# A change to a kernel

A Trainium2 kernel in Tile for eight cores. Each change is traced through the code before it is run; then its result is given, and at the end why.

## The inputs

From the reference program:

~~~python
kernel_name = 'mk_conv_seq_d1_conv_nchw512_d5b107'
_drawn_inputs = setup_float32
def setup_float32(seed: int = 0):
    np.random.seed(seed)
    _w = jnp.asarray
    def _rec_inputs():
        import jax
        import jax.numpy as jnp
        _gk = jax.random.key(0)
        x = 7.22e-05 + 1 * jax.random.normal(jax.random.fold_in(_gk, 1), (16, 512, 32, 32), jnp.float32)
        return x
    x = _rec_inputs()
    def _L0_conv_setup():
        import jax, jax.numpy as jnp
        import numpy as np
        NUM_HEADS = 8
        NUM_GROUPS = 32
        EPS = 1e-05
        def group_norm(x, scale, bias):
            b, c, t = x.shape
            xg = x.reshape(b, NUM_GROUPS, c // NUM_GROUPS, t)
            mean = xg.mean(axis=(2, 3), keepdims=True)
            var = xg.var(axis=(2, 3), keepdims=True)
            xn = ((xg - mean) * jax.lax.rsqrt(var + EPS)).reshape(b, c, t)
            return xn * scale[None, :, None] + bias[None, :, None]
        key = jax.random.key(0)
        ks = jax.random.split(key, 3)
        b, c, h, w = (16, 512, 32, 32)
        x = jax.random.normal(ks[0], (b, c, h, w), dtype=jnp.float32)
        gn_scale = jnp.ones((c,), jnp.float32)
        gn_bias = jnp.zeros((c,), jnp.float32)
        w_qkv = jax.random.normal(ks[1], (3 * c, c), jnp.float32) * c ** (-0.5)
        b_qkv = jnp.zeros((3 * c,), jnp.float32)
        w_proj = jax.random.normal(ks[2], (c, c), jnp.float32) * c ** (-0.5)
        b_proj = jnp.zeros((c,), jnp.float32)
        return {'x': x, 'gn_scale': gn_scale, 'gn_bias': gn_bias, 'w_qkv': w_qkv, 'b_qkv': b_qkv, 'w_proj': w_proj, 'b_proj': b_proj}
    _L0_conv_all = _L0_conv_setup()
    _L0_conv_in = {k: v for k, v in _L0_conv_all.items() if k in ('gn_scale', 'gn_bias', 'w_qkv', 'b_qkv', 'w_proj', 'b_proj', )}
    del _L0_conv_all
    return {
        "x": x,
        "L0_conv_gn_scale": _L0_conv_in["gn_scale"],
        "L0_conv_gn_bias": _L0_conv_in["gn_bias"],
        "L0_conv_w_qkv": _L0_conv_in["w_qkv"],
        "L0_conv_b_qkv": _L0_conv_in["b_qkv"],
        "L0_conv_w_proj": _L0_conv_in["w_proj"],
        "L0_conv_b_proj": _L0_conv_in["b_proj"],
    }
def setup_float32(seed=0):
    import zlib
    import numpy as np
    out = dict(_drawn_inputs(seed))
    spreads = {'L0_conv_gn_scale': (1.0, 0.545),
     'L0_conv_gn_bias': (0.0, 0.1),
     'L0_conv_b_qkv': (0.0, 0.1),
     'L0_conv_b_proj': (0.0, 0.1)}
    factors = {}
    for name, (base, spread) in spreads.items():
        noise = np.random.default_rng([zlib.crc32(name.encode()), seed]).standard_normal(out[name].shape)
        drawn = base * np.exp(spread * noise) if base else spread * noise
        out[name] = jnp.asarray(drawn.astype(out[name].dtype))
    for name, factor in factors.items():
        out[name] = (out[name] * factor).astype(out[name].dtype)
    return out
def setup_inputs():
    return {k: jnp.asarray(v).astype(jnp.bfloat16) for k, v in setup_float32(0).items()}
~~~

## The kernel

This version passes the check below.

~~~python
import contextlib
import numpy as np
import concourse.bass as bass
from concourse import mybir
from concourse.masks import make_identity
from concourse.replica_groups import get_cc_xor_peer_info
BF = mybir.dt.bfloat16
F32 = mybir.dt.float32
ALU = mybir.AluOpType
ACT = mybir.ActivationFunctionType
ENG = mybir.EngineType
PSUM = bass.MemoryType.PSUM
NCORE = 8
IMG = 2
C = 512
T = 1024
CT = 4
NT = 8
NP = 4
EPS = 1e-5
ARMS = 512
ROUNDS = [(0, 0, 512, False), (0, 512, 512, False), (1, 0, 512, False), (1, 512, 256, True), (1, 768, 256, True)]
LO, HI = slice(0, 64), slice(64, 128)
HALF = (LO, HI)
def input_shard_spec():
    return {"x": (("core_a", "core_b", "hbm"), None, None, None)}
def sync_dep():
    return mybir.DependencyInfo(mybir.DependencyClass.Sync, mybir.DependencyReason.DATA)
def kernel(tc, ins, outs):
    nc = tc.nc
    x = ins["x"].rearrange("b c h w -> b c (h w)")
    wqkv, wproj = ins["L0_conv_w_qkv"], ins["L0_conv_w_proj"]
    out = outs[0].rearrange("b c h w -> b c (h w)")
    grp = np.kron(np.eye(8, dtype=np.float32), np.full((16, 16), 1.0 / 16, np.float32))
    grp_d = nc.inline_tensor(grp, name="grp_c")
    recv = nc.dram_tensor("recv_buf", [NCORE, IMG, C, T], BF)
    with contextlib.ExitStack() as st:
        pool = lambda *a, **k: st.enter_context(tc.tile_pool(*a, **k))
        const = pool(name="const", bufs=1)
        raw = pool(name="raw", bufs=1)
        big = pool(name="big", bufs=1)
        work = pool(name="work", bufs=2)
        ppool = pool(name="pp", bufs=8)
        opool = pool(name="op", bufs=1)
        ps_s = pool(name="ps_s", bufs=2, space=PSUM)
        ps_1 = pool(name="ps_1", bufs=1, space=PSUM)
        recv_sb = {r: opool.tile([128, NCORE - 1, CT, n], BF, name=f"recv_sb{r}")
                   for r, (_, _, n, sb) in enumerate(ROUNDS) if sb}
        cc = st.enter_context(tc.collective(
            replica_groups=[list(range(NCORE))],
            shared_outs=[recv[:, :, :, :]] + [t[:] for t in recv_sb.values()], sems=len(ROUNDS)))
        st.enter_context(tc.manual_schedule(engines={ENG.PE, ENG.Activation, ENG.DVE}))
        def relay(before, after):
            nop = nc.gpsimd.nop()
            tc.add_manual_dep(nop.ins, before.ins.name, sync_dep(), reason="row tiles share a bank")
            tc.add_manual_dep(after.ins, nop.ins.name, sync_dep(), reason="row tiles share a bank")
        x_sb = [big.tile([128, CT, T], BF, name=f"x{i}") for i in range(IMG)]
        xn = [big.tile([128, CT, T], BF, name=f"xn{i}") for i in range(IMG)]
        wq_raw = raw.tile([128, NP, 3, C], BF, name="wq_raw")
        wp_raw = raw.tile([128, CT, C], BF, name="wp_raw")
        ident_f = raw.tile([128, 128], F32, name="ident_f")
        warm = raw.tile([128, 512], BF, name="warm")
        grp_sb = const.tile([128, 128], F32, name="grp")
        gam = const.tile([128, CT], BF, name="gam")
        bet = const.tile([128, CT], BF, name="bet")
        bqk = const.tile([128, 2, NP], BF, name="bqk")
        bv = const.tile([128, 8, 64], BF, name="bv")
        bp = const.tile([128, CT], BF, name="bp")
        xv = [x[i].rearrange("(ct p) t -> p ct t", p=128) for i in range(IMG)]
        wv = wqkv.rearrange("(j two t d) c -> j two d t c", j=NP, two=2, t=3)
        bq_v = ins["L0_conv_b_qkv"].rearrange("(j two t d) -> two d t j", j=NP, two=2, t=3)
        def load_w(j, eng):
            for two in range(2):
                eng.dma_start(out=wq_raw[HALF[two], j], in_=wv[j, two])
        nc.vector.memset(warm[:], 0.0)
        for ct in range(CT):
            nc.sync.dma_start(out=x_sb[0][:, ct, :], in_=xv[0][:, ct, :])
        load_w(0, nc.sync)
        nc.sync.dma_start(out=grp_sb[:], in_=grp_d[:, :])
        load_w(1, nc.sync)
        make_identity(nc, ident_f[:])
        nc.gpsimd.dma_start(out=gam[:], in_=ins["L0_conv_gn_scale"].rearrange("(ct p) -> p ct", p=128))
        nc.gpsimd.dma_start(out=bet[:], in_=ins["L0_conv_gn_bias"].rearrange("(ct p) -> p ct", p=128))
        for two in range(2):
            for t in (1, 0):
                nc.gpsimd.dma_start(out=bqk[HALF[two], t, :], in_=bq_v[two, :, t])
        nc.gpsimd.dma_start(out=bv[:], in_=ins["L0_conv_b_qkv"].rearrange("(o h t d) -> t o h d", o=1, t=3, d=64)[2].to_broadcast([128, 8, 64]))
        load_w(2, nc.sync)
        nc.sync.dma_start(out=x_sb[1][:], in_=xv[1])
        load_w(3, nc.sync)
        nc.sync.dma_start(out=wp_raw[:], in_=wproj.rearrange("(ot p) c -> p ot c", p=128))
        nc.gpsimd.dma_start(out=bp[:], in_=ins["L0_conv_b_proj"].rearrange("(ct p) -> p ct", p=128))
        ident = const.tile([128, 128], BF, name="ident")
        nc.vector.tensor_copy(ident[:], ident_f[:])
        mhalf = const.tile([128, CT], F32, name="mhalf")
        nc.gpsimd.memset(mhalf[:], -0.5)
        wT = big.tile([128, CT, NP, 3, 128], BF, name="wT")
        wpT = big.tile([128, CT, C], BF, name="wpT")
        class Norm:
            def __init__(self, i):
                self.i = i
                self.st = work.tile([128, CT, 2, 6], F32, tag="st", name="st")
                self.mv = work.tile([128, CT, 2], F32, tag="mv", name="mv")
            def stats(self, ct, halves=(0, 1)):
                for hf in halves:
                    nc.vector.bn_stats(self.st[:, ct, hf, :], x_sb[self.i][:, ct, hf * 512:hf * 512 + 512])
            def moments(self, cts):
                for ct in cts:
                    nc.vector.bn_aggr(self.mv[:, ct, :], self.st[:, ct])
                sq = work.tile([128, CT], F32, tag="sq0", name="sq0")
                sl = slice(cts[0], cts[-1] + 1, max(1, cts[-1] - cts[0]) if len(cts) == 2 else 1)
                nc.vector.tensor_tensor(sq[:, sl], self.mv[:, sl, 0], self.mv[:, sl, 0], ALU.mult)
                nc.vector.tensor_tensor(self.mv[:, sl, 1], self.mv[:, sl, 1], sq[:, sl], ALU.add)
            def group(self, psum_tile):
                nc.tensor.matmul(psum_tile, lhsT=grp_sb[:], rhs=self.mv[:].rearrange("p a b -> p (a b)"), start=True, stop=True)
                self.g = work.tile([128, CT, 2], F32, tag="g", name="g")
                nc.vector.tensor_copy(self.g[:].rearrange("p a b -> p (a b)"), psum_tile)
                sq = work.tile([128, CT], F32, tag="sq", name="sq")
                var = work.tile([128, CT], F32, tag="var", name="var")
                nc.vector.tensor_tensor(sq[:], self.g[:, :, 0], self.g[:, :, 0], ALU.mult)
                nc.vector.scalar_tensor_tensor(var[:], self.g[:, :, 1], EPS, sq[:], ALU.add, ALU.subtract)
                self.rstd = work.tile([128, CT], F32, tag="rstd", name="rstd")
                nc.gpsimd.tensor_tensor(self.rstd[:], var[:], mhalf[:], ALU.pow)
            def affine(self):
                self.a = work.tile([128, CT], F32, tag="ga", name="ga")
                nc.vector.tensor_tensor(self.a[:], self.rstd[:], gam[:], ALU.mult)
                self.b = work.tile([128, CT], F32, tag="gb", name="gb")
                nc.vector.tensor_tensor(self.b[:], self.g[:, :, 0], self.a[:], ALU.mult)
                nc.vector.tensor_tensor(self.b[:], bet[:], self.b[:], ALU.subtract)
            def apply(self, ct, act=False):
                i = self.i
                if act:
                    nc.scalar.activation(xn[i][:, ct, :], x_sb[i][:, ct, :], ACT.Identity, bias=self.b[:, ct:ct + 1], scale=self.a[:, ct:ct + 1])
                else:
                    nc.vector.tensor_scalar(xn[i][:, ct, :], x_sb[i][:, ct, :], self.a[:, ct:ct + 1], self.b[:, ct:ct + 1], ALU.mult, ALU.add)
        q = [big.tile([128, NP, T], BF, name=f"q{i}") for i in range(IMG)]
        k = [big.tile([128, NP, T], BF, name=f"k{i}") for i in range(IMG)]
        vT = [big.tile([128, NT, 8, 66], BF, name=f"v{i}") for i in range(IMG)]
        attn = [big.tile([128, NT, 8, 64], BF, name=f"attn{i}") for i in range(IMG)]
        rden = const.tile([128, IMG, NT, 8], F32, name="rden")
        def one_bank(tag, shape, dt=F32, name="bank"):
            return ps_1.tile(shape, dt, tag=tag, name=name)
        def m_pair(shape, dt=F32, tag="m"):
            return [ps_1.tile(shape, dt, tag=f"{tag}{u}", name=f"{tag}{u}_ps") for u in range(2)]
        def warm_up(n):
            ps = one_bank("av1", [128, 512], name="warm_ps")
            for _ in range(n):
                nc.tensor.matmul(ps[:], lhsT=warm[:, 0:128], rhs=warm[:], start=True, stop=True)
        def w_tr_wide(j):
            ps = ps_s.tile([128, 3, CT, 128], BF, tag="s", name="ps_w")
            for t in (1, 0, 2):
                for ct in range(CT):
                    nc.tensor.transpose(ps[:, t, ct, :], wq_raw[:, j, t, ct * 128:ct * 128 + 128], ident[:])
            for t in (1, 0, 2):
                nc.scalar.copy(wT[:, :, j, t, :], ps[:, t])
        def evac_qk(i, typ, j, u, ps, act=False):
            dst = (q, k)[typ][i][:, j, u * 512:u * 512 + 512]
            if act:
                nc.scalar.activation(dst, ps[:], ACT.Identity, bias=bqk[:, typ, j:j + 1])
            else:
                nc.vector.tensor_scalar(dst, ps[:], bqk[:, typ, j:j + 1], None, ALU.add)
        def evac_v(i, j, u, ps):
            nc.vector.tensor_tensor(vT[i][:, 4 * u:4 * u + 4, 2 * j:2 * j + 2, 0:64],
                                    ps[:].rearrange("p s (h d) -> p s h d", d=64),
                                    bv[:, 2 * j:2 * j + 2, :].unsqueeze(1).to_broadcast([128, 4, 2, 64]), ALU.add)
        def qk_full(typ, u, tag, act):
            ps = one_bank(tag, [128, 512])
            for ct in range(CT):
                nc.tensor.matmul(ps[:], lhsT=wT[:, ct, 0, typ, :], rhs=xn[0][:, ct, u * 512:u * 512 + 512], start=ct == 0, stop=ct == CT - 1)
            evac_qk(0, typ, 0, u, ps, act)
        def v_full(u):
            ps = one_bank(f"m{u}", [128, 4, 128])
            for s in range(4):
                for ct in range(CT):
                    nc.tensor.matmul(ps[:, s, :], lhsT=xn[0][:, ct, (4 * u + s) * 128:(4 * u + s) * 128 + 128], rhs=wT[:, ct, 0, 2, :],
                                     start=(s == 0 and ct == 0), stop=(s == 3 and ct == CT - 1), skip_group_check=True)
            evac_v(0, 0, u, ps)
        class Swap:
            def __init__(self, shape, steps, evac, pre=None, tag="m"):
                self.shape, self.steps, self.evac, self.pre, self.tag = shape, steps, evac, pre, tag
                self.ps = None
            def phase(self, ph, part=0, parts=1):
                if ph == 0 and part == 0:
                    self.ps = m_pair(self.shape, tag=self.tag)
                    self.lists = [list(self.steps(u, self.ps[u])) for u in range(2)]
                n = len(self.lists[0])
                mm = None
                for idx in range(n * part // parts, n * (part + 1) // parts):
                    for hf in range(2):
                        u = hf ^ ph
                        o, lhsT, rhs = self.lists[u][idx]
                        mm = nc.tensor.matmul(o, lhsT=lhsT[HALF[hf]], rhs=rhs[HALF[hf]], start=(ph == 0 and idx == 0),
                                              stop=(ph == 1 and idx == n - 1), skip_group_check=True)
                        if ph == 1 and idx == 0 and hf == 0:
                            relay(self.last, mm)
                self.last = mm
                if ph == 1 and part == parts - 1:
                    for u in range(2):
                        self.evac(u, self.ps[u])
        def qk_task(i, typ, j):
            def steps(u, ps):
                for ct in range(CT):
                    yield ps[:], wT[:, ct, j, typ, :], xn[i][:, ct, u * 512:u * 512 + 512]
            return Swap([128, 512], steps, lambda u, ps: evac_qk(i, typ, j, u, ps))
        def v_task(i, j):
            def steps(u, ps):
                for s in range(4):
                    for ct in range(CT):
                        yield ps[:, s, :], xn[i][:, ct, (4 * u + s) * 128:(4 * u + s) * 128 + 128], wT[:, ct, j, 2, :]
            return Swap([128, 4, 128], steps, lambda u, ps: evac_v(i, j, u, ps))
        def tr_task(srcs, dst):
            def run():
                n = len(srcs)
                ps = m_pair([128, n, CT, 64], BF, tag="av")
                for a, src in enumerate(srcs):
                    for ct in range(CT):
                        for u in range(2):
                            nc.tensor.transpose(ps[u][:, a, ct, :], src[HALF[u], ct * 128:ct * 128 + 128], ident[HALF[u], HALF[u]])
                for u in range(2):
                    nc.vector.tensor_copy(dst(u), ps[u][:])
            return run
        def w_task(j):
            return tr_task([wq_raw[:, j, t] for t in range(3)], lambda u: wT[:, :, j, :, HALF[u]].rearrange("p ct t o -> p t ct o"))
        wp_task = tr_task([wp_raw[:, t] for t in range(CT)], lambda u: wpT[:].rearrange("p ct (t o) -> p t ct o", o=128)[:, :, :, HALF[u]])
        stage = {}
        attnT = {}
        pending = []
        def attn_tr(i, a):
            t = work.tile([128, CT, 2, 128], BF, tag="attnT", name="attnT")
            attnT[(i, a)] = t
            srcs = [attn[i][:, 2 * a + b].rearrange("p h d -> p (h d)") for b in range(2)]
            return tr_task(srcs, lambda u: t[:, :, :, HALF[u]].rearrange("p ct b t -> p b ct t"))
        def find_round(i, a):
            r = next(r for r, (ri, c0, n, _) in enumerate(ROUNDS) if ri == i and c0 <= a * 256 < c0 + n)
            if r not in stage:
                stage[r] = opool.tile([128, CT, ROUNDS[r][2]], BF, name=f"stage{r}")
            return r, a * 256 - ROUNDS[r][1]
        def proj_task(i, a):
            def steps(u, ps):
                for o in range(2):
                    for ct in range(CT):
                        yield ps[:, o, :], wpT[:, ct, (2 * u + o) * 128:(2 * u + o) * 128 + 128], attnT[(i, a)][:, ct].rearrange("p b t -> p (b t)")
            def evac(u, ps):
                r, off = find_round(i, a)
                for o in range(2):
                    ot = 2 * u + o
                    nc.vector.scalar_tensor_tensor(stage[r][:, ot, off:off + 256], ps[:, o, :], bp[:, ot:ot + 1],
                                                   x_sb[i][:, ot, a * 256:a * 256 + 256], ALU.add, ALU.add)
                if u == 1 and off + 256 == ROUNDS[r][2]:
                    pending.append(r)
            return Swap([128, 2, 256], steps, evac)
        def send(r):
            i, c0, n, sb = ROUNDS[r]
            nc.sync.dma_start(out=out[i].rearrange("(ot p) t -> p ot t", p=128)[:, :, c0:c0 + n], in_=stage[r][:])
            for arm in tc.SwitchCoreId([ENG.Pool, ENG.SP], n=ARMS):
                me = arm.logical % NCORE
                if me:
                    peer = get_cc_xor_peer_info(arm.logical, me, node_id_4=arm.node_id_4)
                    dst = recv_sb[r][:, me - 1] if sb else recv[me, i].rearrange("(ot p) t -> p ot t", p=128)[:, :, c0:c0 + n]
                    cc.remote_dma(dst, stage[r][:], remote_sem=cc.sems[r], pid=peer.peer_pid,
                                  routing_id=peer.peer_routing_id, dma_engine_mask=peer.peer_dma_mask)
                    continue
                inc = sum(bin(get_cc_xor_peer_info(arm.logical + s, s, node_id_4=arm.node_id_4).peer_dma_mask).count("1")
                          for s in range(1, NCORE))
                if r == 0:
                    cc.wait_entry_barrier(synchronizes=[recv[:, :, :, :]])
                if sb:
                    cc.wait_inc(cc.sems[r], inc, acquire=[recv_sb[r][:]])
                    for s in range(1, NCORE):
                        nc.sync.dma_start(out=out[IMG * s + i].rearrange("(ot p) t -> p ot t", p=128)[:, :, c0:c0 + n],
                                          in_=recv_sb[r][:, s - 1])
                else:
                    src = recv[1:NCORE, i, :, c0:c0 + n]
                    cc.wait_inc(cc.sems[r], inc, acquire=[src])
                    nc.sync.dma_start(out=out.rearrange("(r i) c t -> r i c t", i=IMG)[1:NCORE, i, :, c0:c0 + n], in_=src)
        order = [(0, j, a) for j in range(NP) for a in range(4)]
        order += [(1, j, a) for j in range(NP) for a in range(2)]
        order += [(1, j, a) for a in range(2, 4) for j in range(NP)]
        NG = len(order)
        N = 4 * NG
        P = {}
        AV = {}
        nxt = [0]
        def half(m):
            i, j, a = order[m // 4]
            return i, j, 2 * a + (m % 4) // 2, m % 2
        def s_next():
            m = nxt[0]
            nxt[0] += 1
            if m >= N:
                return
            i, j, tt, h = half(m)
            ps = ps_s.tile([128, 2, 4, 128], F32, tag="s", name="s_ps")
            for s in range(4):
                for u in range(2):
                    nc.tensor.matmul(ps[:, u, s, :], lhsT=k[i][HALF[u], j, (4 * h + s) * 128:(4 * h + s) * 128 + 128],
                                     rhs=q[i][HALF[u], j, tt * 128:tt * 128 + 128], start=s == 0, stop=s == 3, skip_group_check=True)
            P[m] = ppool.tile([128, 2, 4, 128], BF, tag="p", name="p")
            nc.scalar.activation(P[m][:], ps[:], ACT.Exp, scale=0.125)
        def av_run(g, seq):
            for hs, typ in seq:
                m = 4 * g + hs
                i, j, tt, h = half(m)
                mm = None
                for s in range(4):
                    for hf in range(2):
                        u = hf ^ typ
                        mm = nc.tensor.matmul(AV["ps"][u][:, hs // 2, :], lhsT=P[m][HALF[hf], u, s, :],
                                              rhs=vT[i][HALF[hf], 4 * h + s, 2 * j + u, 0:65],
                                              start=(hs == 0 and typ == 0 and s == 0), stop=(hs == 3 and typ == 0 and s == 3),
                                              skip_group_check=True)
                        if s == 0 and hf == 0 and typ != AV["typ"]:
                            relay(AV["mm"], mm)
                            AV["typ"] = typ
                AV["mm"] = mm
        def normalise(g):
            i, j, a = order[g]
            rd = [rden[:, i, 2 * a:2 * a + 2, 2 * j + u] for u in range(2)]
            for u in range(2):
                nc.vector.reciprocal(rd[u], AV["ps"][u][:, :, 64])
            for u in range(2):
                nc.vector.tensor_tensor(attn[i][:, 2 * a:2 * a + 2, 2 * j + u, :], AV["ps"][u][:, :, 0:64],
                                        rd[u].unsqueeze(2).to_broadcast([128, 2, 64]), ALU.mult)
        n0, n1 = Norm(0), Norm(1)
        junk = work.tile([128, T], BF, tag="junk", name="junk")
        n0.stats(0)
        n0.stats(2)
        nc.scalar.activation(junk[:], x_sb[0][:, 1, :], ACT.Square, scale=1.0 / 32, accum_out=n0.mv[:, 1, 1:2])
        nc.scalar.activation(junk[:], x_sb[0][:, 1, :], ACT.Identity, scale=1.0 / 1024, accum_out=n0.mv[:, 1, 0:1])
        n0.stats(3)
        n0.moments((0,))
        n0.moments((2, 3))
        warm_up(20)
        w_tr_wide(0)
        n0.group(one_bank("m0", [128, 2 * CT])[:])
        n0.affine()
        w_tr_wide(1)
        warm_up(6)
        for ct in range(CT):
            n0.apply(ct, act=ct == 3)
        for i in range(IMG):
            nc.gpsimd.memset(vT[i][:, :, :, 64:65], 1.0)
        qk_full(1, 0, "m0", False)
        qk_full(0, 0, "m1", True)
        qk_full(1, 1, "av0", False)
        s_next()
        qk_full(0, 1, "av1", False)
        s_next()
        v_full(0)
        v_full(1)
        s_next()
        qkv = lambda i, j: [qk_task(i, 1, j), qk_task(i, 0, j), v_task(i, j)]
        slots = []
        for i in range(IMG):
            for j in range(NP):
                if (i, j) != (0, 0):
                    slots += qkv(i, j)
        between = {}
        after_a = {}
        between[0] = w_task(2)
        between[1] = w_task(3)
        between[2] = wp_task
        for ct in range(CT):
            after_a[1 + ct] = lambda ct=ct: n1.stats(ct)
        def g1():
            n1.moments((0, 1, 2, 3))
            n1.group(one_bank("av0", [128, 2 * CT])[:])
        def g2():
            n1.affine()
            n1.apply(0)
            n1.apply(1)
        def g3():
            n1.apply(2)
            n1.apply(3)
        between[5] = g1
        after_a[6] = g2
        after_a[7] = g3
        done = {(0, a): 16 for a in range(4)}
        done.update({(1, 0): 24, (1, 1): 24, (1, 2): 28})
        for (i, a), g in done.items():
            g = max(g, len(slots))
            while len(slots) < g:
                slots.append(None)
            between[g - 1] = attn_tr(i, a)
            slots.append(proj_task(i, a))
        final = proj_task(1, 3)
        task = None
        for g in range(NG):
            if task:
                task.phase(1, 0, 2)
            s_next()
            if task:
                task.phase(1, 1, 2)
            if g in after_a:
                after_a[g]()
            AV["ps"] = m_pair([128, 2, 65], tag="av")
            AV["typ"] = 0
            av_run(g, [(0, 0), (1, 0)])
            s_next()
            av_run(g, [(0, 1), (1, 1), (2, 1), (3, 1)])
            s_next()
            av_run(g, [(2, 0), (3, 0)])
            normalise(g)
            task = slots[g] if g < len(slots) else None
            if task:
                task.phase(0)
            s_next()
            if g in between:
                between[g]()
            while pending:
                send(pending.pop(0))
        attn_tr(1, 3)()
        final.phase(0)
        final.phase(1)
        while pending:
            send(pending.pop(0))
~~~

## The check

Each version is built for the chip and then run in the instruction-level simulator with its race detector on. The run must end, and the outputs must be finite and agree with the reference within bounds. A version can fail by a data race, a semaphore race, a deadlock, NaN or inf, wrong values, a read of memory that it has not written, or a refusal by the build. The simulator fills memory that was never written with NaN and refuses most reads of bytes that still belong to an earlier tile. Tile gives a tile its slot at its first write; tiles of one tag take their slots in the order in which the code first writes them, while other ready work may be reordered; a deadlock over slots is found when the kernel is built.

## Change 1, to the kernel above

~~~diff
--- before.py
+++ after.py
@@ -20,6 +20,7 @@
 EPS = 1e-5
 ARMS = 512
 ROUNDS = [(0, 0, 512, False), (0, 512, 512, False), (1, 0, 512, False), (1, 512, 256, True), (1, 768, 256, True)]
+AHEAD = 12
 LO, HI = slice(0, 64), slice(64, 128)
 HALF = (LO, HI)
 def input_shard_spec():
@@ -40,7 +41,7 @@
         raw = pool(name="raw", bufs=1)
         big = pool(name="big", bufs=1)
         work = pool(name="work", bufs=2)
-        ppool = pool(name="pp", bufs=8)
+        ppool = pool(name="pp", bufs=AHEAD + 2)
         opool = pool(name="op", bufs=1)
         ps_s = pool(name="ps_s", bufs=2, space=PSUM)
         ps_1 = pool(name="ps_1", bufs=1, space=PSUM)
@@ -49,13 +50,13 @@
         cc = st.enter_context(tc.collective(
             replica_groups=[list(range(NCORE))],
             shared_outs=[recv[:, :, :, :]] + [t[:] for t in recv_sb.values()], sems=len(ROUNDS)))
-        st.enter_context(tc.manual_schedule(engines={ENG.PE, ENG.Activation, ENG.DVE}))
+        st.enter_context(tc.manual_schedule(engines={ENG.PE, ENG.Activation, ENG.DVE, ENG.Pool, ENG.SP}))
         def relay(before, after):
             nop = nc.gpsimd.nop()
             tc.add_manual_dep(nop.ins, before.ins.name, sync_dep(), reason="row tiles share a bank")
             tc.add_manual_dep(after.ins, nop.ins.name, sync_dep(), reason="row tiles share a bank")
         x_sb = [big.tile([128, CT, T], BF, name=f"x{i}") for i in range(IMG)]
-        xn = [big.tile([128, CT, T], BF, name=f"xn{i}") for i in range(IMG)]
+        xn = [big.tile([128, CT, T], BF, tag=("late" if i == 0 else "xn1"), name=f"xn{i}") for i in range(IMG)]
         wq_raw = raw.tile([128, NP, 3, C], BF, name="wq_raw")
         wp_raw = raw.tile([128, CT, C], BF, name="wp_raw")
         ident_f = raw.tile([128, 128], F32, name="ident_f")
@@ -127,16 +128,16 @@
                 self.b = work.tile([128, CT], F32, tag="gb", name="gb")
                 nc.vector.tensor_tensor(self.b[:], self.g[:, :, 0], self.a[:], ALU.mult)
                 nc.vector.tensor_tensor(self.b[:], bet[:], self.b[:], ALU.subtract)
-            def apply(self, ct, act=False):
+            def apply(self, ct, act=False, c=slice(0, T)):
                 i = self.i
                 if act:
-                    nc.scalar.activation(xn[i][:, ct, :], x_sb[i][:, ct, :], ACT.Identity, bias=self.b[:, ct:ct + 1], scale=self.a[:, ct:ct + 1])
+                    nc.scalar.activation(xn[i][:, ct, c], x_sb[i][:, ct, c], ACT.Identity, bias=self.b[:, ct:ct + 1], scale=self.a[:, ct:ct + 1])
                 else:
-                    nc.vector.tensor_scalar(xn[i][:, ct, :], x_sb[i][:, ct, :], self.a[:, ct:ct + 1], self.b[:, ct:ct + 1], ALU.mult, ALU.add)
+                    nc.vector.tensor_scalar(xn[i][:, ct, c], x_sb[i][:, ct, c], self.a[:, ct:ct + 1], self.b[:, ct:ct + 1], ALU.mult, ALU.add)
         q = [big.tile([128, NP, T], BF, name=f"q{i}") for i in range(IMG)]
         k = [big.tile([128, NP, T], BF, name=f"k{i}") for i in range(IMG)]
         vT = [big.tile([128, NT, 8, 66], BF, name=f"v{i}") for i in range(IMG)]
-        attn = [big.tile([128, NT, 8, 64], BF, name=f"attn{i}") for i in range(IMG)]
+        attn = [big.tile([128, NT, 8, 64], BF, name="attn0"), None]
         rden = const.tile([128, IMG, NT, 8], F32, name="rden")
         def one_bank(tag, shape, dt=F32, name="bank"):
             return ps_1.tile(shape, dt, tag=tag, name=name)
@@ -208,16 +209,19 @@
                     for ct in range(CT):
                         yield ps[:, s, :], xn[i][:, ct, (4 * u + s) * 128:(4 * u + s) * 128 + 128], wT[:, ct, j, 2, :]
             return Swap([128, 4, 128], steps, lambda u, ps: evac_v(i, j, u, ps))
-        def tr_task(srcs, dst):
+        def tr_task(srcs, dst, cts=range(CT), act=()):
             def run():
                 n = len(srcs)
-                ps = m_pair([128, n, CT, 64], BF, tag="av")
+                ps = m_pair([128, n, len(cts), 64], BF, tag="av")
                 for a, src in enumerate(srcs):
-                    for ct in range(CT):
+                    for c, ct in enumerate(cts):
                         for u in range(2):
-                            nc.tensor.transpose(ps[u][:, a, ct, :], src[HALF[u], ct * 128:ct * 128 + 128], ident[HALF[u], HALF[u]])
+                            nc.tensor.transpose(ps[u][:, a, c, :], src[HALF[u], ct * 128:ct * 128 + 128], ident[HALF[u], HALF[u]])
                 for u in range(2):
-                    nc.vector.tensor_copy(dst(u), ps[u][:])
+                    if u in act:
+                        nc.scalar.copy(dst(u), ps[u][:])
+                    else:
+                        nc.vector.tensor_copy(dst(u), ps[u][:])
             return run
         def w_task(j):
             return tr_task([wq_raw[:, j, t] for t in range(3)], lambda u: wT[:, :, j, :, HALF[u]].rearrange("p ct t o -> p t ct o"))
@@ -225,15 +229,19 @@
         stage = {}
         attnT = {}
         pending = []
-        def attn_tr(i, a):
-            t = work.tile([128, CT, 2, 128], BF, tag="attnT", name="attnT")
-            attnT[(i, a)] = t
-            srcs = [attn[i][:, 2 * a + b].rearrange("p h d -> p (h d)") for b in range(2)]
-            return tr_task(srcs, lambda u: t[:, :, :, HALF[u]].rearrange("p ct b t -> p b ct t"))
+        def attn_tr(i, a, cts=range(CT), act=()):
+            def run():
+                if (i, a) not in attnT:
+                    attnT[(i, a)] = work.tile([128, CT, 2, 128], BF, tag="attnT", name="attnT")
+                t = attnT[(i, a)]
+                srcs = [attn[i][:, 2 * a + b].rearrange("p h d -> p (h d)") for b in range(2)]
+                tr_task(srcs, lambda u: t[:, cts[0]:cts[-1] + 1, :, HALF[u]].rearrange("p ct b t -> p b ct t"), cts, act)()
+            return run
         def find_round(i, a):
             r = next(r for r, (ri, c0, n, _) in enumerate(ROUNDS) if ri == i and c0 <= a * 256 < c0 + n)
             if r not in stage:
-                stage[r] = opool.tile([128, CT, ROUNDS[r][2]], BF, name=f"stage{r}")
+                flat = opool.tile([128, CT * 512], BF, tag="stage", bufs=2, name="stage")
+                stage[r] = flat[:, 0:CT * ROUNDS[r][2]].rearrange("p (ct t) -> p ct t", ct=CT)
             return r, a * 256 - ROUNDS[r][1]
         def proj_task(i, a):
             def steps(u, ps):
@@ -251,13 +259,13 @@
             return Swap([128, 2, 256], steps, evac)
         def send(r):
             i, c0, n, sb = ROUNDS[r]
-            nc.sync.dma_start(out=out[i].rearrange("(ot p) t -> p ot t", p=128)[:, :, c0:c0 + n], in_=stage[r][:])
+            nc.sync.dma_start(out=out[i].rearrange("(ot p) t -> p ot t", p=128)[:, :, c0:c0 + n], in_=stage[r])
             for arm in tc.SwitchCoreId([ENG.Pool, ENG.SP], n=ARMS):
                 me = arm.logical % NCORE
                 if me:
                     peer = get_cc_xor_peer_info(arm.logical, me, node_id_4=arm.node_id_4)
                     dst = recv_sb[r][:, me - 1] if sb else recv[me, i].rearrange("(ot p) t -> p ot t", p=128)[:, :, c0:c0 + n]
-                    cc.remote_dma(dst, stage[r][:], remote_sem=cc.sems[r], pid=peer.peer_pid,
+                    cc.remote_dma(dst, stage[r], remote_sem=cc.sems[r], pid=peer.peer_pid,
                                   routing_id=peer.peer_routing_id, dma_engine_mask=peer.peer_dma_mask)
                     continue
                 inc = sum(bin(get_cc_xor_peer_info(arm.logical + s, s, node_id_4=arm.node_id_4).peer_dma_mask).count("1")
@@ -274,22 +282,33 @@
                     cc.wait_inc(cc.sems[r], inc, acquire=[src])
                     nc.sync.dma_start(out=out.rearrange("(r i) c t -> r i c t", i=IMG)[1:NCORE, i, :, c0:c0 + n], in_=src)
         order = [(0, j, a) for j in range(NP) for a in range(4)]
-        order += [(1, j, a) for j in range(NP) for a in range(2)]
-        order += [(1, j, a) for a in range(2, 4) for j in range(NP)]
+        order += [(1, j, a) for j in range(2) for a in range(3)]
+        order += [(1, j, a) for j in range(2, NP) for a in range(2)]
+        order += [(1, j, 2) for j in range(2, NP)] + [(1, j, 3) for j in range(NP)]
         NG = len(order)
         N = 4 * NG
         P = {}
         AV = {}
         nxt = [0]
+        done = [0]
         def half(m):
             i, j, a = order[m // 4]
             return i, j, 2 * a + (m % 4) // 2, m % 2
-        def s_next():
+        clock = [0.0]
+        exp_end = {-2: 0.0, -1: 0.0}
+        have = {}
+        def pe(ns):
+            clock[0] += ns
+        def s_next(extra=False):
             m = nxt[0]
-            nxt[0] += 1
-            if m >= N:
+            if m >= N or m - done[0] > AHEAD:
                 return
             i, j, tt, h = half(m)
+            if extra and (exp_end[m - 2] + 60 > clock[0] or have[(i, j)] > clock[0]):
+                return
+            nxt[0] += 1
+            clock[0] = max(clock[0], exp_end[m - 2] + 60) + 264
+            exp_end[m] = max(exp_end[m - 1], clock[0] + 180) + 960
             ps = ps_s.tile([128, 2, 4, 128], F32, tag="s", name="s_ps")
             for s in range(4):
                 for u in range(2):
@@ -313,6 +332,7 @@
                             relay(AV["mm"], mm)
                             AV["typ"] = typ
                 AV["mm"] = mm
+                pe(132)
         def normalise(g):
             i, j, a = order[g]
             rd = [rden[:, i, 2 * a:2 * a + 2, 2 * j + u] for u in range(2)]
@@ -324,11 +344,11 @@
         n0, n1 = Norm(0), Norm(1)
         junk = work.tile([128, T], BF, tag="junk", name="junk")
         n0.stats(0)
+        n0.moments((0,))
         n0.stats(2)
         nc.scalar.activation(junk[:], x_sb[0][:, 1, :], ACT.Square, scale=1.0 / 32, accum_out=n0.mv[:, 1, 1:2])
         nc.scalar.activation(junk[:], x_sb[0][:, 1, :], ACT.Identity, scale=1.0 / 1024, accum_out=n0.mv[:, 1, 0:1])
         n0.stats(3)
-        n0.moments((0,))
         n0.moments((2, 3))
         warm_up(20)
         w_tr_wide(0)
@@ -336,8 +356,9 @@
         n0.affine()
         w_tr_wide(1)
         warm_up(6)
-        for ct in range(CT):
-            n0.apply(ct, act=ct == 3)
+        for hf in range(2):
+            for ct in range(CT):
+                n0.apply(ct, act=ct == 3, c=slice(hf * 512, hf * 512 + 512))
         for i in range(IMG):
             nc.gpsimd.memset(vT[i][:, :, :, 64:65], 1.0)
         qk_full(1, 0, "m0", False)
@@ -349,19 +370,21 @@
         v_full(0)
         v_full(1)
         s_next()
-        qkv = lambda i, j: [qk_task(i, 1, j), qk_task(i, 0, j), v_task(i, j)]
+        W = {(i, j): [qk_task(i, 1, j), qk_task(i, 0, j), v_task(i, j)] for i in range(IMG) for j in range(NP)}
         slots = []
-        for i in range(IMG):
-            for j in range(NP):
-                if (i, j) != (0, 0):
-                    slots += qkv(i, j)
-        between = {}
-        after_a = {}
-        between[0] = w_task(2)
-        between[1] = w_task(3)
-        between[2] = wp_task
-        for ct in range(CT):
-            after_a[1 + ct] = lambda ct=ct: n1.stats(ct)
+        for ij in [(0, 1), (0, 2), (0, 3), (1, 0), (1, 1)]:
+            slots += [(t, ij if n == 1 else None) for n, t in enumerate(W[ij])]
+        PJ = lambda i, a: (proj_task(i, a), None)
+        (k2, q2, v2), (k3, q3, v3) = W[(1, 2)], W[(1, 3)]
+        slots += [(k2, None), PJ(0, 0), PJ(0, 1), (q2, (1, 2)), (v2, None), (k3, None), (q3, (1, 3)), (v3, None),
+                  PJ(0, 2), PJ(0, 3), None, PJ(1, 0), PJ(1, 1), PJ(1, 2)]
+        slots += [None] * (NG - len(slots))
+        have = {ij: 1e12 for ij in W}
+        have[(0, 0)] = 0.0
+        between = {0: w_task(2), 1: w_task(3), 2: wp_task}
+        after_a = {1 + ct: (lambda ct=ct: n1.stats(ct)) for ct in range(CT)}
+        for g, t in [(15, (0, 0)), (16, (0, 1)), (22, (0, 2)), (23, (0, 3)), (25, (1, 0)), (26, (1, 1)), (27, (1, 2))]:
+            between[g] = attn_tr(*t)
         def g1():
             n1.moments((0, 1, 2, 3))
             n1.group(one_bank("av0", [128, 2 * CT])[:])
@@ -375,42 +398,91 @@
         between[5] = g1
         after_a[6] = g2
         after_a[7] = g3
-        done = {(0, a): 16 for a in range(4)}
-        done.update({(1, 0): 24, (1, 1): 24, (1, 2): 28})
-        for (i, a), g in done.items():
-            g = max(g, len(slots))
-            while len(slots) < g:
-                slots.append(None)
-            between[g - 1] = attn_tr(i, a)
-            slots.append(proj_task(i, a))
-        final = proj_task(1, 3)
+        F = {"typ": 0}
+        def f_steps(u, srcs):
+            for o in range(2):
+                ot = 2 * u + o
+                for c in srcs:
+                    if c == "x":
+                        yield F["ps"][u][:, o, :], ident, x_sb[1][:, ot, 768:1024]
+                    else:
+                        yield F["ps"][u][:, o, :], wpT[:, c, ot * 128:ot * 128 + 128], attnT[(1, 3)][:, c].rearrange("p b t -> p (b t)")
+        def f_phase(typ, srcs, first=False):
+            if first:
+                F["ps"] = m_pair([128, 2, 256])
+            lists = [list(f_steps(u, srcs)) for u in range(2)]
+            mm = None
+            for idx in range(len(lists[0])):
+                for hf in range(2):
+                    u = hf ^ typ
+                    o, lhsT, rhs = lists[u][idx]
+                    mm = nc.tensor.matmul(o, lhsT=lhsT[HALF[hf]], rhs=rhs[HALF[hf]], start=first and idx == 0, stop=False, skip_group_check=True)
+                    if idx == 0 and hf == 0 and typ != F["typ"]:
+                        relay(F["last"], mm)
+                        F["typ"] = typ
+            F["last"] = mm
+            pe(132 * len(lists[0]))
+        filler = {(NG - 2, 0): lambda: f_phase(0, ("x", 0, 1), first=True), (NG - 2, 1): lambda: f_phase(1, ("x", 0, 1)),
+                  (NG - 1, 0): lambda: f_phase(1, (2,)), (NG - 1, 1): lambda: f_phase(0, (2,))}
+        between[NG - 3] = attn_tr(1, 3, range(2))
+        between[NG - 2] = attn_tr(1, 3, range(2, 3))
         task = None
+        clock[0] = exp_end[2] - 1500
         for g in range(NG):
+            if order[g][0] == 1 and attn[1] is None:
+                attn[1] = big.tile([128, NT, 8, 64], BF, tag="late", name="attn1")
+            done[0] = 4 * g
             if task:
-                task.phase(1, 0, 2)
+                task[0].phase(1, 0, 2)
+                pe(530)
             s_next()
             if task:
-                task.phase(1, 1, 2)
+                task[0].phase(1, 1, 2)
+                pe(530)
+                if task[1]:
+                    have[task[1]] = clock[0] + 1500
             if g in after_a:
                 after_a[g]()
             AV["ps"] = m_pair([128, 2, 65], tag="av")
             AV["typ"] = 0
             av_run(g, [(0, 0), (1, 0)])
             s_next()
-            av_run(g, [(0, 1), (1, 1), (2, 1), (3, 1)])
+            if (g, 0) in filler:
+                filler[(g, 0)]()
+            av_run(g, [(0, 1), (1, 1)])
+            s_next(extra=True)
+            av_run(g, [(2, 1), (3, 1)])
             s_next()
+            if (g, 1) in filler:
+                filler[(g, 1)]()
             av_run(g, [(2, 0), (3, 0)])
             normalise(g)
-            task = slots[g] if g < len(slots) else None
+            task = slots[g]
+            while pending:
+                send(pending.pop(0))
             if task:
-                task.phase(0)
+                task[0].phase(0)
+                pe(1060)
+            else:
+                s_next(extra=True)
             s_next()
             if g in between:
                 between[g]()
-            while pending:
-                send(pending.pop(0))
-        attn_tr(1, 3)()
-        final.phase(0)
-        final.phase(1)
-        while pending:
-            send(pending.pop(0))
+                pe(280)
+            if not task:
+                s_next(extra=True)
+        attn_tr(1, 3, range(3, 4), act=(1,))()
+        r, off = find_round(1, 3)
+        t = attnT[(1, 3)][:, 3].rearrange("p b t -> p (b t)")
+        for u in range(2):
+            for o in range(2):
+                ot = 2 * u + o
+                nc.tensor.matmul(F["ps"][u][:, o, :], lhsT=wpT[:, 3, ot * 128:ot * 128 + 128], rhs=t, start=False, stop=o == 1, skip_group_check=True)
+            for o in range(2):
+                ot = 2 * u + o
+                dst = stage[r][:, ot, off:off + 256]
+                if u:
+                    nc.scalar.activation(dst, F["ps"][u][:, o, :], ACT.Identity, bias=bp[:, ot:ot + 1])
+                else:
+                    nc.vector.tensor_scalar(dst, F["ps"][u][:, o, :], bp[:, ot:ot + 1], None, ALU.add)
+        send(r)
~~~

### Trace

1. Hunks in order.
 - `AHEAD = 12`; `ppool` goes from 8 to 14 slots of tag `p`.
 - `manual_schedule` now also covers Pool and SP.
 - `xn[0]` gets tag `late`, and `attn[1]` becomes a later tile of that tag.
 - `apply` takes a column slice.
 - `tr_task` and `attn_tr` take `cts` and `act`; the `attnT` tile is made at run time.
 - `stage` becomes one tag with 2 slots, used by `send`.
 - `order` is rearranged for image 1.
 - `s_next` gains a clock model, a cap and `extra` calls; `av_run` adds `pe(132)`.
 - `n0.moments((0,))` moves earlier.
 - `slots`, `have` and `between` are rewritten.
 - The last projection is split into `f_phase` and a tail on banks `m0`/`m1`.

2. Space. Each `p` tile is 2*4*128*2 = 2 KiB, so the pool grows by 12 KiB. `attn[1]` shares 8 KiB with `xn[0]`. Stages fall from 3*4+2*2 = 16 KiB to 8 KiB. The net is -4 KiB, so space closes.

3. Pool and SP in program order. Does a relay nop make a cycle? `relay` is called right after `mm` is made. The nop waits for an older PE matmul, and no Pool instruction lies between `mm` and its nop. Core 0's `cc.wait_inc` delays its own Pool and SP, but the other arms only send after the entry point, so no cycle of cores appears. How `remote_dma` reports local completion for the reuse of `stage` is not printed.

4. Tag `late`. The last readers of `xn[0]` are the `(0,3)` tasks in slots 6 to 8, finished in g=9. `attn[1]` is made at g=16 and first written by `normalise(16)`. `[128,8,8,64]` and `[128,4,1024]` are both 8 KiB. Closed by `if order[g][0] == 1 and attn[1] is None`.

5. `attnT` and `stage`. The `attnT` tile for (1,3) is first written at g=29 and needs the slot of (1,1), whose projection (slot 27) ends in g=28. Stage 2 reuses stage 0, whose `send(0)` is emitted at g=18, before the first `PJ(1,0)` evacuation in g=27. Stage 4 comes after `send(2)`. The emission order holds.

6. Slots of `p`. The cap is `m - done[0] > AHEAD`, so at group g the largest issue is m = 4g+12. Live tiles are 4g..4g+12, which is 13 of 14. The evicted tile m-14 is below 4g, so its readers are already emitted. No slot deadlock.

7. Does every P exist in time? Three calls precede the loop, and four regular calls follow per group. Without extras, nxt at the end of group g is 4g+7; `av_run(g)` needs at most 4g+3. Closed.

8. The opposite question: can `s_next` run too far ahead, to a head pair whose q is not yet evacuated? Only `extra` calls test `have[(i, j)]`; a regular call tests only the cap. Call the surplus over 4g+7 the lead. The cap limits nxt to 4g+13, a lead of 6.

9. First m of each pair, and when its q is emitted (the slot's phase 1, in the following group, after the first `s_next`):
 - (0,1): m=16, slot 1, g=2.
 - (0,2): m=32, slot 4, g=5.
 - (0,3): m=48, slot 7, g=8.
 - (1,0): m=64, slot 10, g=11.
 - (1,1): m=76, slot 13, g=14.
 - (1,2): m=88, slot 18, g=19.
 - (1,3): m=96, slot 21, g=22.
 
 The slot indices follow from 15 entries for the first five pairs, then k2=15, PJ=16, PJ=17, q2=18, v2=19, k3=20, q3=21. In `order`, groups 22 and 23 are pair (1,2) and 24 and 25 are (1,3), so 24*4 = 96. Pair (1,2) is out of reach: it would need a lead of 9 at the start of g=19. Pair (1,3) needs only a lead of 5: nxt at the start of g=22 is 91 plus the lead.

10. The clock by hand. After three calls `exp_end[2]` = 3384 and `clock[0]` = 1884.
 - g=0: the extra is tested at 3972 against 4404, refused. The group ends at clock 6536 with `exp_end[6]` = 7396.
 - g=1: the extra for m=9 is tested at 8652 against 8530, taken. It ends at clock 11720 with exp_end 12580, a gap of 860. Lead 1.
 - g=2: the extra for m=14 at 13836 against 13714, taken. Gap 860 again, because `between[2]` adds 280. Lead 2.

11. From here clocks are relative to the group's start. With a gap of 860, the first exp ends at max(860, 974)+960 = 1934; the extra is tested at 2116 against 1994 and taken. If no `between` follows, the gap becomes 1140. With a gap of 1140, the first exp ends at 2100, the test is 2160 > 2116, and the extra is refused; the gap stays 1140. So an extra is taken in the group after a `between` entry.
 - g=3: taken, lead 3.
 - g=4 and g=5: refused; `between[5]` resets the gap to 860.
 - g=6: taken for m=32, whose `have` was set in g=5. Lead 4.
 - g=7 to g=15: refused. `between[15]` resets the gap.
 - g=16: nxt starts at 71, extra m=73 taken, lead 5; `between[16]` resets again.
 - g=17: nxt starts at 76, extra m=78 taken, last regular m=80, which is 12 above 68. nxt=81, lead 6.

12. Following the regular calls: g=18 issues 81..84, g=19 issues 85..88, g=20 issues 89..92, g=21 issues 93..96. The last, m=96, has 96-84 = 12, and 12 > 12 is false, so it is issued. g=19's m=88 comes after q2's evacuation, which is safe.

13. For m=96, `half(96)` gives (1, 3, 0, 0), so `rhs=q[i][HALF[u], j, tt * 128:tt * 128 + 128]` reads `q[1][:, 3, 0:128]`. At that point q3 (slot 21) has run only `task[0].phase(0)`; `evac_qk` runs at `if ph == 1 and part == parts - 1`, in g=22. k3 (slot 20) was evacuated earlier in g=21. No other line writes pair 3 of `q[1]`. PE is manually ordered, so the read stands before the write, and the later evacuation is merely a write after a read. Even a lead of 5 would fail, since the first call of g=22 precedes `phase(1, 1, 2)`.

14. Remaining places. The f-phases add x through `ident` by halves, and `x_sb` plus `bp` restores the residual. The changes of row tile have relays. The tail's full-height matmuls wait for the `attnT` copies, which follow transposes issued after the last half-height matmul. ScalarE reading PSUM into SBUF is legal by the Trainium skill's PSUM page. `apply` by halves covers columns 0:512 and 512:1024. None adds a fault.

15. Ranking: the unwritten read of `q[1]` pair 3 in g=21 is fixed at trace time, since the clock is plain Python, and is certain on every schedule. Those bytes belong to `q1` but were never written, so a read of unwritten memory is forecast. NaN through the exp of P[96] is the same fault seen later, and the nearest alternative label.

Verdict before the run: it reads memory that it has not written, or goes out of bounds (chance of passing: 4 in 100).

### Result

The version read memory that it had not written, or went out of bounds.

~~~text
concourse.bass_interp.WorkerFailure: Worker process crashed during simulation: 6 (exit code 1)
Worker 6 raised RuntimeError: Attempt to read data for sbuf tensor q1_174 (id: 27) accessed memory that's uninitialized
~~~

## Trying a fix

Step 13 found this fault: the `q1` of the message is `q[1]`, whose pair 3 is read by m=96 in g=21 before q3's `evac_qk` in g=22. Worker 6 runs the same order as every core. Regular `s_next` calls need the readiness test too.

~~~diff
--- before.py
+++ after.py
@@ -305,5 +305,6 @@
                 return
             i, j, tt, h = half(m)
-            if extra and (exp_end[m - 2] + 60 > clock[0] or have[(i, j)] > clock[0]):
+            ready = have.get((i, j), 0.0)
+            if ready > 1e11 or (extra and (exp_end[m - 2] + 60 > clock[0] or ready > clock[0])):
                 return
             nxt[0] += 1
~~~

m=96 is refused in g=21 and at the first call of g=22, then issued after `have[(1, 3)]` is set. Three later calls of g=22 reach 98 and five of g=23 reach 103, while `av_run(24)` needs 99. The default 0.0 serves the three calls before `have` is filled. No tile is added and the cap on P stands. The main remaining risk is a second fault around the reused `stage` slots and their remote sends. Chance of passing: 85 in 100.

The patched version passed the check.

The run confirms that the readiness test closes the unwritten read, and no further fault showed in the simulator; the patched version was not run on a chip. It cures the fault: m=96 now stands behind q3's evacuation in program order. It gives up two issues of scores, at the last call of group 21 and the first call of group 22, so the lead falls from 6 to 4. Lowering `AHEAD` to 10 would also close it, by capping the lead at 4 in every group; at 11, the first call of group 22 could still issue m=96.

## Why change 1 failed

The deciding rule is that a tile's bytes must be written before a matmul reads them in program order; it comes from the code and the check's description. PE follows that order, and a write placed later is only a write after a read. Before the change there were no extra calls: four calls a group kept the scores behind each pair's evacuation. A chip would be harmed: the scores would use stale bytes.

The trace in hindsight. The forecast was right. Step 13 decided it, resting on the lead of 6 in steps 10 to 12; recounting gives the same clocks and groups. Step 3 is false in "Core 0's `cc.wait_inc` delays its own Pool and SP": by default the call executes nothing and holds no engine; later accesses to the acquired buffers wait, here the `nc.sync.dma_start` that reads `src` or `recv_sb[r]`. Step 3 also left open how `remote_dma` reports completion for the reuse of `stage`; those lines are not printed. The failing run stopped before settling that, but the patched version keeps the same `stage` reuse and passed.

To carry over. When a change lets score matmuls run ahead under a distance cap, compare the furthest index issued in each group with the group in which that pair's q and k are evacuated, and where the two fall in one group compare their places in it, for ordinary calls as well as the gated extra ones.
